# A change to a kernel

A Trainium2 kernel in raw Bass. Each change is traced through the code before it is run; then its result is given, and at the end why.

## The inputs

The reference program's inputs, by name, type and shape:

~~~text
x: float32 [1, 128, 128]
ctx_768: float32 [1, 2048, 96]
mask_BxS2_bk0: bool [1, 2048]
mask_BxS2_bf1: bool [1, 2048]
L0_xattn_Wq: float32 [128, 1024]
L0_xattn_Wk: float32 [96, 1024]
L0_xattn_Wv: float32 [96, 1024]
L0_xattn_Wo: float32 [1024, 128]
L0_xattn_bo: float32 [128]
L0_attn_Wa_w: float32 [32, 128]
L0_attn_Wa_b: float32 [32]
L0_attn_B_w: float32 [32, 128]
L0_attn_C_w: float32 [128, 32]
L0_attn_D_w: float32 [128, 128]
L0_ffn_gate_w: float32 [128, 8]
L0_ffn_gate_b: float32 [8]
L0_ffn_w1: float32 [8, 128, 512]
L0_ffn_b1: float32 [8, 512]
L0_ffn_w2: float32 [8, 512, 128]
L0_ffn_b2: float32 [8, 128]
L1_xattn_Wq: float32 [128, 128]
L1_xattn_bq: float32 [128]
L1_xattn_Wk: float32 [96, 128]
L1_xattn_bk: float32 [128]
L1_xattn_Wv: float32 [96, 128]
L1_xattn_bv: float32 [128]
L1_xattn_Wo: float32 [128, 128]
L1_xattn_bo: float32 [128]
L1_attn_in_proj_w: float32 [512, 128]
L1_attn_conv_w: float32 [256, 4]
L1_attn_conv_b: float32 [256]
L1_attn_x_proj_w: float32 [33, 256]
L1_attn_A_log: float32 [256, 16]
L1_attn_D_param: float32 [256]
L1_attn_dt_w: float32 [256, 1]
L1_attn_dt_b: float32 [256]
L1_attn_out_w: float32 [128, 256]
L1_attn_ln_g: float32 [256]
L1_attn_ln_b: float32 [256]
L1_ffn_gate_w: float32 [64, 128]
L1_ffn_gate_bias: float32 [64]
L1_ffn_eg_w: float32 [64, 64, 128]
L1_ffn_eu_w: float32 [64, 64, 128]
L1_ffn_ed_w: float32 [64, 128, 64]
L1_ffn_sg_w: float32 [128, 128]
L1_ffn_su_w: float32 [128, 128]
L1_ffn_sd_w: float32 [128, 128]
L2_xattn_ln_x_g: float32 [96]
L2_xattn_ln_x_b: float32 [96]
L2_xattn_ln_l_g: float32 [128]
L2_xattn_ln_l_b: float32 [128]
L2_xattn_qn_g: float32 [64]
L2_xattn_kn_g: float32 [64]
L2_xattn_Wq: float32 [128, 128]
L2_xattn_Wkv: float32 [256, 96]
L2_xattn_Wlkv: float32 [256, 128]
L2_xattn_Wo: float32 [128, 128]
L2_xattn_bo: float32 [128]
L2_attn_Wq: float32 [128, 128]
L2_attn_bq: float32 [128]
L2_attn_Wk: float32 [128, 128]
L2_attn_bk: float32 [128]
L2_attn_Wv: float32 [128, 128]
L2_attn_bv: float32 [128]
L2_attn_Wo: float32 [128, 128]
L2_attn_bo: float32 [128]
L2_ffn_router_w: float32 [32, 128]
L2_ffn_expert_weights: float32 [32, 128, 128]
L3_xattn_Wq: float32 [128, 128]
L3_xattn_Wk: float32 [96, 128]
L3_xattn_Wv: float32 [96, 128]
L3_xattn_Wo: float32 [128, 128]
L3_attn_Wq: float32 [128, 128]
L3_attn_Wk: float32 [128, 128]
L3_attn_Wv: float32 [128, 128]
L3_ffn_kernel: bfloat16 [128, 128]
L3_ffn_input_scale: float32 [1]
L3_ffn_kernel_scale: float32 [1]
L3_ffn_bias: bfloat16 [128]
~~~

## The kernel

This version passes the check below. Parts that the changes do not touch are left out, as marked.

~~~python
from contextlib import ExitStack
import concourse.bass as bass
from concourse import mybir
F32 = mybir.dt.float32
F32R = mybir.dt.float32r
BF16 = mybir.dt.bfloat16
FP8 = mybir.dt.float8e4
U8 = mybir.dt.uint8
ALU = mybir.AluOpType
ACT = mybir.ActivationFunctionType
AX = mybir.AxisListType
T = 128
D = 128
C = 96
S = 2048
NC = S // 128
# ... lines 17 to 47 left out
SPEC_L3 = [("wq", D, D), ("wk", C, D), ("wv", C, D), ("wo", D, D), ("sqT", D, D), ("skT", D, D), ("svT", D, D)]
def perceiver(nc, a, out):
    ctx = ExitStack()
    with ctx:
        sems = {}
        def sem(name):
            if name not in sems:
                sems[name] = ctx.enter_context(nc.semaphore(name))
            return sems[name]
# ... lines 57 to 62 left out
        ks_region = sb("ks_region", [128, 16384])
# ... lines 64 to 66 left out
        ctxT = sb("ctxT", [128, S])
# ... lines 68 to 71 left out
        with nc.sbuf_tensor("ctxR", [C, S], F32R) as ctxR, nc.sbuf_tensor("qkR", [C, H * T], F32R) as qkR:
            pass
        v3 = sb("v3", [128, NC, D])
# ... lines 75 to 112 left out
        scr = pbuf[:, :, :].rearrange("p a b -> p (a b)")
# ... lines 114 to 131 left out
        def bank(i, n=1):
            return ps[:, 512 * i:512 * (i + n)]
        k_scr = nc.dram_tensor("k_scr", [2, 3, D, S], BF16, kind="Internal").ap()
# ... lines 135 to 146 left out
        def pool_then(ins):
            chain["pool"] += 1
            ins.then_inc(sem("pool_step"), 1)
            nc.gpsimd.wait_ge(sem("pool_step"), chain["pool"])
        V, A, PE, G = nc.vector, nc.scalar, nc.tensor, nc.gpsimd
# ... lines 152 to 158 left out
            V.tensor_scalar(xn[:, :], x[:, :], mv[:, 0:1], rstd[:, :], ALU.subtract, ALU.mult)\
                .then_inc(sem("ln_xn"), 1)
            V.wait_ge(sem("ln_xn"), k + 1)
            if k == 6:
                return
            V.wait_ge(sem("ln_t"), turned(k))
            V.tensor_copy(xnT[:, :], bank(7)[:, 0:128]).then_inc(sem("ln_xnT"), 1)
        def norm_act(k):
            A.wait_ge(sem("ln_stats"), k + 1)
            act_then(A.activation(lnv[:, :], mv[:, 1:2], ACT.Ln, bias=eps[:, :]))
            A.activation(rstd[:, :], lnv[:, :], ACT.Exp, scale=-0.5).then_inc(sem("ln_rstd"), 1)
        def norm_pe(k):
            PE.wait_ge(sem("ln_xn"), k + 1)
            PE.transpose(bank(7)[:, 0:128], xn[:, :], ident[:, :]).then_inc(sem("ln_t"), 1)
            PE.wait_ge(sem("ln_xnT"), turned(k))
        def top_k(n, k, dst):
            width = n + 8 - k
            dve_then(V.memset(lw[:, n:width], SENT))
            dve_then(V.max(top[:, :], lw[:, 0:width]))
            dve_then(V.memset(top2[:, :], SENT))
            dve_then(V.tensor_copy(top2[:, 0:k], top[:, 0:k]))
            dve_then(V.match_replace(lr[:, 0:width], top2[:, :], lw[:, 0:width], TAKEN))
            dve_then(V.tensor_tensor(dst, lr[:, 0:n], lw[:, 0:n], ALU.not_equal))
        def split_dve(src, t1, t2, part):
            dve_then(V.tensor_copy(part(0), src))
            dve_then(V.tensor_tensor(t1, src, part(0), ALU.subtract))
            dve_then(V.tensor_copy(part(1), t1))
            dve_then(V.tensor_tensor(t2, t1, part(1), ALU.subtract))
        def load(eng, dst, src, group):
            eng.dma_start(dst, src).then_inc(sem("d_" + group), 16)
        kreg = [w32, r32]
        def kv_views(n):
            t = kreg[n]
            kt = t[:, 0:2048]
# ... lines 193 to 202 stand in the diff
            for i, c in enumerate(chunks):
                mm = PE.matmul(ps[:, 512 * first + 128 * i:512 * first + 128 * i + 128],
                               ctxT[0:C, 128 * c:128 * c + 128], wv, start=True, stop=True)
            mm.then_inc(sem("v_mm"), 1)
        V3_PARTS = (range(12, NC), range(0, 12))
        def values3_act(part, first):
            A.wait_ge(sem("v_mm"), 2 + part)
            c = V3_PARTS[part]
            A.activation(v3[:, c[0]:c[-1] + 1, :].rearrange("p c d -> p (c d)"),
                         ps[:, 512 * first:512 * first + 128 * len(c)], ACT.Copy).then_inc(sem("v_ev"), 1)
        def keys_act():
            kt, _, _ = kv_views(0)
            for j in range(4):
# ... lines 216 to 223 stand in the diff
            pool_then(G.tensor_copy(parts[:, 1, :], res))
            pool_then(G.tensor_tensor(kt, res, parts[:, 1, :], ALU.subtract))
            G.tensor_copy(parts[:, 2, :], kt).then_inc(sem("k_parts"), 1)
        def stack_keys_sync(n):
            _, _, parts = kv_views(n)
            sy = nc.sync
            sy.wait_ge(sem("k_parts"), n + 1)
            sy.dma_start(k_scr[n].rearrange("i p s -> p i s"), parts).then_inc(sem("d_kscr"), 16)
            sy.wait_ge(sem("d_kscr"), 16 * (n + 1))
            for r in range(9):
                src = k_scr[n, r % 3].rearrange("(h d) s -> d h s", h=H)
                if n == 1 and r == 0:
                    sy.wait_ge(sem("x2_done"), 1)
                sy.dma_start(KS[SHIFT + HD * r:SHIFT + HD * (r + 1), :, :], src).then_inc(sem("d_ks"), 16)
        def stack_queries_pe(n, j):
            PE.wait_ge(sem("q_parts"), n + 1)
            rows = slice(32 * j, 32 * j + 32)
            for hh in range(QH):
                for i in range(3):
                    at = 2 * 3 * HD - 3 * HD * i
                    mm = PE.matmul(bank(j)[0:KROWS, 128 * hh:128 * hh + 128], qsel[rows, hh, at:at + KROWS],
                                   qpart[rows, i, :], start=(i == 0), stop=(i == 2), tile_position=(32 * j, 0))
            mm.then_inc(sem("q_stack"), 1)
        def stack_queries_act(n):
            for j in range(4):
                A.wait_ge(sem("q_stack"), 4 * n + j + 1)
                A.activation(qs[0:KROWS, 512 * j:512 * j + 512], bank(j)[0:KROWS, :], ACT.Copy)\
                    .then_inc(sem("qs"), 1)
        def selection_dve():
            dve_then(V.tensor_reduce(sel32[:, :], identb[:, :].rearrange("p (g n) -> p n g", g=4)[:, 0:16, :],
                                     AX.X, ALU.max))
            dve_then(V.memset(qsel[:, :, :], 0.0))
            for r in range(3):
                at = SHIFT + 2 * 3 * HD + HD * r
# ... lines 258 to 262 left out
        P = [scr[:, 512 * i:512 * i + 512] for i in range(PBUFS)]
        num, den = scr[:, 2048:2560], scr[:, 2560:3072]
        E = v3[:, :, :].rearrange("p c d -> p (c d)")
# ... lines 266 to 293 left out
        def scores_pe(k, b):
# ... lines 295 to 299 left out
            if k == 0:
                mm = PE.matmul(bank(2 + b % 2), ctxT[0:C + H, 128 * c:128 * c + 128],
# ... lines 302 to 309 left out
        def products_pe(k, b):
# ... lines 311 to 322 left out
            else:
                v = v1 if k == 1 else v3
# ... lines 325 to 330 left out
        def core_pe(k, extra):
            for a in range(8):
# ... lines 333 to 337 left out
                if k == 0 and a % 2 == 1:
                    keys_pe(0, (a // 2,))
            if k == 0:
                PE.wait_ge(sem("k_ev"), 1)
# ... lines 342 to 496 left out
        q0T = scr[0:DH0, 0:2048]
        o0 = v1[:, :, :].rearrange("p c d -> p (c d)")[:, 0:H * C].rearrange("p (h c) -> p h c", h=H)
        oT = QK[0:C, :].rearrange("p (h q) -> p h q", h=H)
        vT = v3[0:DH0, :, :]
# ... lines 501 to 557 left out
        def x0_act():
            for g in range(4):
                A.wait_ge(sem("x0_qk"), g + 1)
                A.activation(QK[0:C, 512 * g:512 * g + 512], bank(4 + g)[0:C, :], ACT.Copy)\
# ... lines 562 to 597 left out
        def rec_pe():
# ... lines 599 to 603 left out
            values_pe(0, 3)
# ... lines 605 to 608 left out
        def rec_act():
# ... lines 610 to 614 left out
            A.activation(v1[:, :, :].rearrange("p c d -> p (c d)"), bank(3, 4), ACT.Copy).then_inc(sem("v_ev"), 1)
# ... lines 616 to 630 left out
        def moe0_pe():
# ... lines 632 to 636 left out
            def up(e):
                if e >= 2:
                    PE.wait_ge(sem("m0_relu"), e - 1)
                for c in range(4):
                    mm = PE.matmul(bank(e % 2)[:, 128 * c:128 * c + 128], w1_0[:, e, 128 * c:128 * c + 128],
                                   xnT[:, :], start=True, stop=True)
                mm.then_inc(sem("m0_up"), 1)
# ... lines 644 to 651 left out
            up(0)
            for e in range(8):
                if e + 1 < 8:
                    up(e + 1)
# ... lines 656 to 674 left out
        def normalise_context_pool():
            G.wait_ge(sem("ctx_rstd"), 1)
            c = ctx1[:, :, 0:C]
            pool_then(G.tensor_tensor(c, c, ctx_mv[:, :, 0:1].to_broadcast([128, NC, C]), ALU.subtract))
            G.tensor_tensor(c, c, ctx_rstd[:, :].unsqueeze(2).to_broadcast([128, NC, C]), ALU.mult)\
                .then_inc(sem("ctx_norm"), 1)
        def moe0_dve():
# ... lines 682 to 684 left out
            V.sem_inc(sem("m0_sel"), 1)
            stats = v3[:, 0, 0:6 * NC].rearrange("p (c i) -> p c i", c=NC)
            for e in range(8):
                for c in range(4 * (e % 4), 4 * (e % 4) + 4):
                    i = V.bn_stats(stats[:, c, :], ctx1[:, c, 0:C]) if e < 4 else \
                        V.bn_aggr(ctx_mv[:, c, :], stats[:, c, :])
                dve_then(i)
                V.wait_ge(sem("m0_down"), e + 1)
                V.scalar_tensor_tensor(x[:, :], bank(2 + e % 2)[:, 0:128], sel[:, e:e + 1], x[:, :],
                                       ALU.mult, ALU.add).then_inc(sem("m0_acc"), 1)
                V.wait_ge(sem("m0_acc"), e + 1)
            V.sem_inc(sem("ctx_stats"), 1)
            V.wait_ge(sem("m0_selT"), 1)
            V.tensor_copy(selT[:, :], bank(4)[0:8, 0:128]).then_inc(sem("m0_selTe"), 1)
            V.wait_ge(sem("m0_selT"), 2)
            dve_then(V.tensor_tensor(x[:, :], bank(5)[:, 0:128], x[:, :], ALU.add))
        KR = ks_region
        dA = KR[:, 0:4096].rearrange("p (c n t) -> p c n t", c=2, n=16)
        xB = KR[:, 4096:8192].rearrange("p (c n t) -> p c n t", c=2, n=16)
        hs = KR[:, 8192:12288].rearrange("p (c n t) -> p c n t", c=2, n=16)
        bc = KR[0:96, 12288:12416].bitcast(BF16)
        bc_rest = KR[0:96, 12800:13056]
        bc_w = KR[:, 12416:12800].rearrange("p (k c r i) -> p k c r i", k=2, c=2, r=3)
        mamba = pbuf[:, :, :].rearrange("p a b -> p (a b)")
        def mw(i):
            return mamba[:, 256 * i:256 * i + 256]
        xc, sz, t1, t2, dt_, z_, y_, yc = (mw(i) for i in range(8))
        dtrep = mw(8)
        xpad = mamba[:, 2304:2304 + 2 * (T + 3)].rearrange("p (c t) -> p c t", c=2)
        negA = sb("negA", [128, 32])
        def c2(ap):
            return ap.rearrange("p (c t) -> p c t", c=2)
        def mamba_pe():
            for c in range(4):
# ... lines 719 to 724 stand in the diff
            mm.then_inc(sem("mb_mm"), 1)
            PE.wait_ge(sem("mb_w"), 1)
            for k in range(2):
                for c in range(2):
                    mm = PE.matmul(bank(2)[0:96, 128 * k:128 * k + 128],
                                   bc_w[:, k, c, :, :].rearrange("p r i -> p (r i)"), c2(xc)[:, c, :],
                                   start=(c == 0), stop=(c == 1))
# ... lines 732 to 737 stand in the diff
                                   start=True, stop=True)
                mm.then_inc(sem("mb_mm"), 1)
            PE.wait_ge(sem("mb_dve"), 3)
            for c in range(2):
                mm = PE.matmul(bank(0)[:, 0:128], c256[:, :], c2(y_)[:, c, :], start=(c == 0), stop=(c == 1))
            mm.then_inc(sem("mb_mm"), 1)
            PE.wait_ge(sem("mb_dve"), 4)
            for c in range(2):
                mm = PE.matmul(bank(1)[:, 0:128], c256[:, :], c2(t1)[:, c, :], start=(c == 0), stop=(c == 1))
            mm.then_inc(sem("mb_mm"), 1)
            PE.wait_ge(sem("mb_dve"), 5)
            for c in range(2):
                mm = PE.matmul(bank(2)[:, 0:128], c2(yc)[:, c, :], w("l1", "outT")[:, 128 * c:128 * c + 128],
                               start=(c == 0), stop=(c == 1))
            mm.then_inc(sem("mb_mm"), 1)
        def sigmoid(dst, src, signal):
            act_then(A.activation(dst, src, ACT.Exp, scale=-1.0))
            act_then(A.activation(dst, dst, ACT.Ln, bias=one[:, :]))
            A.activation(dst, dst, ACT.Exp, scale=-1.0).then_inc(signal, 1)
        def mamba_act():
            A.wait_ge(sem("mb_mm"), 1)
            A.wait_ge(sem("mb_xin"), 1)
            A.activation(negA[:, :], w("l1", "alog"), ACT.Exp).then_inc(sem("mb_negA"), 1)
# ... lines 761 to 766 stand in the diff
            A.wait_ge(sem("mb_conv"), 3)
            for c in range(2):
                for n in range(16):
                    i = A.activation(dA[:, c, n, :], c2(dt_)[:, c, :], ACT.Exp,
                                     scale=negA[:, 16 * c + n:16 * c + n + 1])
                i.then_inc(sem("mb_act"), 1)
            A.wait_ge(sem("mb_mm"), 7)
            act_then(A.activation(r1[:, :], bank(1)[:, 0:128], ACT.Ln, bias=eps[:, :]))
            A.activation(r1[:, :], r1[:, :], ACT.Exp, scale=-0.5).then_inc(sem("mb_act"), 1)
        def mamba_dve():
            cw, cb = w("l1", "convw"), w("l1", "convb")
            dve_then(V.memset(xpad[:, :, 0:3], 0.0))
            V.wait_ge(sem("mb_mm"), 1)
            V.tensor_copy(xpad[:, :, 3:T + 3], bank(0)[:, 0:256].rearrange("p (c t) -> p c t", c=2))\
                .then_inc(sem("mb_xin"), 1)
            V.wait_ge(sem("mb_xin"), 1)
            for c in range(2):
                dve_then(V.tensor_scalar(c2(xc)[:, c, :], xpad[:, c, 0:T], cw[:, 4 * c:4 * c + 1], cb[:, c:c + 1],
                                         ALU.mult, ALU.add))
                for k in range(1, 4):
                    dve_then(V.scalar_tensor_tensor(c2(xc)[:, c, :], xpad[:, c, k:k + T],
                                                    cw[:, 4 * c + k:4 * c + k + 1], c2(xc)[:, c, :],
                                                    ALU.mult, ALU.add))
            V.sem_inc(sem("mb_conv"), 1)
            V.wait_ge(sem("mb_act"), 1)
            dve_then(V.tensor_tensor(sz, bank(0)[:, 256:512], sz, ALU.mult))
            dve_then(V.tensor_copy(c2(dtrep), c2(w("l1", "xpT"))[:, :, 0:1].to_broadcast([128, 2, 128])))
            V.wait_ge(sem("mb_negA"), 1)
            dve_then(V.tensor_scalar(negA[:, :], negA[:, :], -1.0, None, ALU.mult))
            V.wait_ge(sem("mb_act"), 2)
            V.tensor_tensor(xc, xc, t1, ALU.mult).then_inc(sem("mb_dve"), 1)
            V.wait_ge(sem("mb_dve"), 1)
            V.wait_ge(sem("mb_mm"), 2)
            for c in range(2):
# ... lines 801 to 803 left out
            V.sem_inc(sem("mb_conv"), 1)
# ... lines 805 to 813 left out
            V.sem_inc(sem("mb_conv"), 1)
# ... lines 815 to 831 left out
            V.sem_inc(sem("mb_dve"), 1)
# ... lines 833 to 838 left out
            for c in range(2):
                dve_then(V.tensor_scalar(c2(yc)[:, c, :], c2(yc)[:, c, :], w("l1", "lng")[:, c:c + 1],
                                         w("l1", "lnb")[:, c:c + 1], ALU.mult, ALU.add))
            V.tensor_tensor(yc, yc, sz, ALU.mult).then_inc(sem("mb_dve"), 1)
            V.wait_ge(sem("mb_mm"), 8)
            dve_then(V.tensor_tensor(x[:, :], bank(2)[:, 0:128], x[:, :], ALU.add))
        egT, euT = r32[:, 0:4096], r32[:, 4096:8192]
        edT = w32[:, 0:4096].rearrange("p (m n) -> p m n", m=32)
        shared_e, shared_h = scr[:, 2048:2176], scr[:, 2176:2304]
        def moe1_pe():
            PE.matmul(bank(6)[:, 128:192], xnT[:, :], w("l1", "gateT"), start=True, stop=True)\
                .then_inc(sem("m1_gate"), 1)
            PE.matmul(bank(4)[:, 0:128], w("l1", "sgT"), xnT[:, :], start=True, stop=True)
            PE.matmul(bank(5)[:, 0:128], w("l1", "suT"), xnT[:, :], start=True, stop=True)\
                .then_inc(sem("m1_up"), 1)
            PE.wait_ge(sem("d_eg"), 48)
            def up(u):
                b = 2 * (u % 2)
                for t, wt in ((0, egT), (1, euT)):
                    for m in range(4 * u, 4 * u + 4):
                        mm = PE.matmul(bank(b + t)[:, 128 * (m % 4):128 * (m % 4) + 128], wt[:, 128 * m:128 * m + 128],
                                       xnT[:, :], start=True, stop=True)
                mm.then_inc(sem("m1_up"), 1)
            def down(u):
                PE.wait_ge(sem("m1_h"), u + 2)
                for m in range(4 * u, 4 * u + 4):
                    mm = PE.matmul(bank(6)[:, 0:128], scr[:, 1024 + 512 * (u % 2) + 128 * (m % 4):
                                                        1152 + 512 * (u % 2) + 128 * (m % 4)], edT[:, m, :],
                                   start=False, stop=(m == 31), skip_group_check=True)
                mm.then_inc(sem("m1_down"), 1)
            up(0)
            up(1)
            PE.wait_ge(sem("m1_comb"), 1)
            PE.transpose(bank(7)[:, 0:128], att[:, :], ident[:, :]).then_inc(sem("m1_combT"), 1)
            PE.wait_ge(sem("m1_h"), 1)
# ... lines 874 to 883 stand in the diff
            down(7)
        def moe1_act():
            A.wait_ge(sem("m1_gate"), 1)
# ... lines 887 to 898 stand in the diff
            dve_then(V.tensor_scalar(lr[:, 0:64], lr[:, 0:64], 1.0, None, ALU.add))
            dve_then(V.reciprocal(lr[:, 0:64], lr[:, 0:64]))
            dve_then(V.tensor_tensor(sm[:, :], lr[:, 0:64], gbias[:, :], ALU.add))
            dve_then(V.tensor_reduce(lw[:, 0:8], sm[:, :].rearrange("p (g e) -> p g e", g=8), AX.X, ALU.max))
            top_k(8, 4, sel[:, 0:8])
            dve_then(V.tensor_tensor(sm[:, :].rearrange("p (g e) -> p g e", g=8),
                                     sm[:, :].rearrange("p (g e) -> p g e", g=8),
                                     sel[:, 0:8].unsqueeze(2).to_broadcast([128, 8, 8]), ALU.mult))
            dve_then(V.tensor_copy(lw[:, 0:64], sm[:, :]))
            top_k(64, 6, sel[:, :])
            dve_then(V.tensor_tensor(sm[:, :], sm[:, :], sel[:, :], ALU.mult))
            dve_then(V.tensor_reduce(sc1[:, :], sm[:, :], AX.X, ALU.add))
            dve_then(V.tensor_scalar(sc1[:, :], sc1[:, :], 1e-8, None, ALU.add))
            dve_then(V.reciprocal(sc1[:, :], sc1[:, :]))
            V.tensor_scalar(att[:, :].rearrange("p (i e) -> p i e", i=2),
                            sm[:, :].unsqueeze(1).to_broadcast([128, 2, 64]), sc1[:, :], None, ALU.mult)\
                .then_inc(sem("m1_comb"), 1)
            V.wait_ge(sem("m1_combT"), 1)
            dve_then(V.tensor_copy(attT[:, :], bank(7)[:, 0:128]))
            V.wait_ge(sem("m1_sig"), 2)
            dve_then(V.tensor_tensor(shared_e, bank(4)[:, 0:128], shared_e, ALU.mult))
            V.tensor_tensor(shared_h, bank(5)[:, 0:128], shared_e, ALU.mult).then_inc(sem("m1_h"), 1)
            for u in range(8):
                b = 2 * (u % 2)
                e = scr[:, 512 * (u % 2):512 * (u % 2) + 512]
                context_first_dve(u)
                V.wait_ge(sem("m1_sig"), u + 3)
                dve_then(V.tensor_tensor(e, bank(b), e, ALU.mult))
                dve_then(V.tensor_tensor(e, bank(b + 1), e, ALU.mult))
                if u >= 2:
                    V.wait_ge(sem("m1_down"), u - 1)
                V.tensor_tensor(scr[:, 1024 + 512 * (u % 2):1536 + 512 * (u % 2)]
                                .rearrange("p (m t) -> p m t", m=4),
                                e.rearrange("p (m t) -> p m t", m=4),
                                attT[:, :].unsqueeze(1).to_broadcast([128, 4, T]), ALU.mult)\
                    .then_inc(sem("m1_h"), 1)
                context_rest_dve(u)
            V.wait_ge(sem("m1_down"), 8)
            dve_then(V.tensor_tensor(x[:, :], bank(6)[:, 0:128], x[:, :], ALU.add))
        KL = S + T
        KQ = KL + T
        kq2 = KR[:, 0:KQ]
        aux = KR[:, 2304:2304 + KQ]
        vv = KR[:, 4608:4608 + 17 * D].rearrange("p (c d) -> p c d", c=17)
# ... lines 943 to 954 stand in the diff
            return slice(512 * j, 512 * j + n)
        def context_turn_pe(u):
            if u >= CJ:
                return
            if u == 0:
                PE.wait_ge(sem("ctx_norm"), 1)
            else:
                PE.wait_ge(sem("xa_ctx"), u)
            if u >= 3:
                PE.wait_ge(sem("xa_clamped"), u - 2)
            for c in range(4 * u, 4 * u + 4):
                mm = PE.transpose(bank(4)[0:C, 128 * (c % 4):128 * (c % 4) + 128], ctx1[:, c, 0:C], ident[:, :])
            mm.then_inc(sem("xa_turned"), 1)
        def context_keys_pe(u):
            j = u - 1
            if 0 <= j < CJ:
                PE.wait_ge(sem("xa_ctx"), j + 1)
                if j:
                    PE.wait_ge(sem("xa_key_out"), j)
                PE.matmul(bank(5), w("l2", "wkvT")[:, 0:128], xcn[:, chunk(j)], start=True, stop=True)\
                    .then_inc(sem("xa_key"), 1)
                if j:
                    PE.wait_ge(sem("xa_value_out"), j)
                for c in range(4 * j, 4 * j + 4):
                    mm = PE.matmul(bank(7)[:, 128 * (c % 4):128 * (c % 4) + 128], xcn[:, 128 * c:128 * c + 128],
                                   w("l2", "wkvT")[:, 128:256], start=True, stop=True)
                mm.then_inc(sem("xa_value"), 1)
            j = u - 2
            if 0 <= j < CJ:
                PE.wait_ge(sem("xa_key_square"), j + 1)
                PE.wait_ge(sem("xa_ctx"), min(u + 1, CJ))
                if j:
                    PE.wait_ge(sem("xa_clamped"), j)
                PE.matmul(bank(4), half64[:, :], aux[:, chunk(j)], start=True, stop=True)\
                    .then_inc(sem("xa_length"), 1)
        def context_act(u):
            if u < CJ:
                A.wait_ge(sem("xa_turned"), u + 1)
                A.activation(xcn[:, chunk(u)], bank(4)[0:C, :], ACT.Identity, bias=w("l2", "lxb"),
                             scale=w("l2", "lxg")).then_inc(sem("xa_ctx"), 1)
            j = u - 1
            if 0 <= j < CJ:
                A.wait_ge(sem("xa_key"), j + 1)
                A.activation(kq2[:, chunk(j)], bank(5), ACT.Copy).then_inc(sem("xa_key_out"), 1)
                A.wait_ge(sem("xa_key_out"), j + 1)
                A.activation(aux[:, chunk(j)], kq2[:, chunk(j)], ACT.Square).then_inc(sem("xa_key_square"), 1)
            j = u - 2
            if 0 <= j < CJ:
                A.wait_ge(sem("xa_clamped"), j + 1)
                act_then(A.activation(aux[:, chunk(j)], aux[:, chunk(j)], ACT.Ln))
                A.activation(aux[:, chunk(j)], aux[:, chunk(j)], ACT.Exp, scale=-0.5)\
                    .then_inc(sem("xa_key_rstd"), 1)
        def context_first_dve(u):
            j = u - 3
            if 0 <= j < CJ:
                V.wait_ge(sem("xa_key_rstd"), j + 1)
                V.scalar_tensor_tensor(kq2[:, chunk(j)], kq2[:, chunk(j)], w("l2", "kng"), aux[:, chunk(j)],
                                       ALU.mult, ALU.mult)
        def context_rest_dve(u):
            j = u - 1
            if 0 <= j < CJ:
                V.wait_ge(sem("xa_value"), j + 1)
                V.tensor_copy(vv[:, 4 * j:4 * j + 4, :].rearrange("p c d -> p (c d)"), bank(7))\
                    .then_inc(sem("xa_value_out"), 1)
            j = u - 2
            if 0 <= j < CJ:
                V.wait_ge(sem("xa_length"), j + 1)
                V.tensor_scalar(aux[:, chunk(j)], bank(4), 1e-16, None, ALU.max).then_inc(sem("xa_clamped"), 1)
        SJ = 5
        def x2_scores_pe(h, j):
            n = min(512, KL - 512 * j)
            PE.matmul(bank(j)[:, 0:n], qm[:, h, :], kq2[:, chunk(j, n)], start=True, stop=False)
            return PE.matmul(bank(j)[:, 0:n], onesb, mrow[:, chunk(j, n)], start=False, stop=True)
        def x2_turn_pe(h, i):
            PE.wait_ge(sem("x2_exp"), SJ * h + i + 1)
            if i >= 2 or h == 1:
                PE.wait_ge(sem("x2_te"), SJ * h + i - 1)
            if h == 1 and i == 1:
                PE.wait_ge(sem("x2_te"), SJ)
            for c in range(4 * i, min(4 * i + 4, 17)):
                mm = PE.transpose(bank(5 + i % 2)[:, 128 * (c % 4):128 * (c % 4) + 128],
                                  pp[:, 128 * c:128 * c + 128], ident[:, :])
            mm.then_inc(sem("x2_t"), 1)
        def x2_products_pe(h):
            for c in range(17):
                if c % 4 == 0:
                    PE.wait_ge(sem("x2_te"), SJ * h + c // 4 + 1)
                mm = PE.matmul(bank(7)[:, 128 * h:128 * h + 128], ppT[:, c, :], vv[:, c, :],
# ... lines 1043 to 1063 stand in the diff
                mm = x2_scores_pe(0, j)
            mm.then_inc(sem("x2_s"), 1)
            PE.wait_ge(sem("v_ev"), 2)
            values_pe(1, 5, V3_PARTS[1])
            PE.wait_ge(sem("v_ev"), 3)
            for j in range(SJ):
                PE.wait_ge(sem("x2_exp"), j + 1)
                mm = x2_scores_pe(1, j)
                if j == SJ - 1:
                    mm.then_inc(sem("x2_s"), 1)
                x2_turn_pe(0, j)
            x2_products_pe(0)
            for j in range(SJ):
                x2_turn_pe(1, j)
            x2_products_pe(1)
            PE.wait_ge(sem("x2_dve"), 5)
            PE.transpose(bank(0)[:, 0:128], att[:, :], ident[:, :]).then_inc(sem("x2_mm"), 1)
            PE.wait_ge(sem("x2_dve"), 6)
            PE.matmul(bank(1)[:, 0:128], attT[:, :], w("l2", "woT"), start=True, stop=False)
            PE.matmul(bank(1)[:, 0:128], ones[0:1, :], w("l2", "bo"), start=False, stop=True)\
                .then_inc(sem("x2_mm"), 1)
        def x2_act():
            A.wait_ge(sem("x2_ls"), 1)
            act_then(A.activation(lnv[:, :], mv[:, 1:2], ACT.Ln, bias=eps[:, :]))
            A.activation(rstd[:, :], lnv[:, :], ACT.Exp, scale=-0.5).then_inc(sem("x2_r"), 1)
            A.wait_ge(sem("x2_lat"), 1)
            A.activation(aux[:, S:KQ], kq2[:, S:KQ], ACT.Square).then_inc(sem("x2_square"), 1)
# ... lines 1091 to 1096 stand in the diff
                A.wait_ge(sem("x2_m"), h + 1)
                for j in range(SJ):
                    n = min(512, KL - 512 * j)
                    if h == 1:
                        A.wait_ge(sem("x2_t"), j + 1)
                    A.activation(pp[:, chunk(j, n)], bank(j)[:, 0:n], ACT.Exp, bias=nm[:, h:h + 1],
                                 accum_out=sums[:, SJ * h + j:SJ * h + j + 1]).then_inc(sem("x2_exp"), 1)
        def x2_dve():
            dve_then(V.bn_stats(st[:, :], xn[:, :]))
            V.bn_aggr(mv[:, :], st[:, :]).then_inc(sem("x2_ls"), 1)
            V.wait_ge(sem("x2_r"), 1)
            V.wait_ge(sem("x2_ls"), 1)
            V.tensor_scalar(att[:, :], xn[:, :], mv[:, 0:1], rstd[:, :], ALU.subtract, ALU.mult)\
                .then_inc(sem("x2_dve"), 1)
            V.wait_ge(sem("x2_mm"), 1)
            V.tensor_scalar(lnT, bank(4)[:, 0:128], w("l2", "llg"), w("l2", "llb"), ALU.mult, ALU.add)\
                .then_inc(sem("x2_dve"), 1)
# ... lines 1114 to 1122 stand in the diff
            dve_then(V.scalar_tensor_tensor(kq2[:, S:KL], kq2[:, S:KL], w("l2", "kng"), aux[:, S:KL],
                                            ALU.mult, ALU.mult))
            dve_then(V.scalar_tensor_tensor(kq2[:, KL:KQ], kq2[:, KL:KQ], w("l2", "qng"), aux[:, KL:KQ],
                                            ALU.mult, ALU.mult))
            for h in range(2):
# ... lines 1128 to 1133 stand in the diff
                V.tensor_reduce(nm[:, h:h + 1], ps[:, 0:KL], AX.X, ALU.max, negate=True).then_inc(sem("x2_m"), 1)
            largest(0)
            for h in range(2):
                for i in range(SJ):
                    V.wait_ge(sem("x2_t"), SJ * h + i + 1)
                    if h == 1 and i == 0:
                        V.wait_ge(sem("x2_mm"), 4)
                    n = min(4, 17 - 4 * i)
                    V.tensor_copy(ppT[:, 4 * i:4 * i + n, :].rearrange("p c q -> p (c q)"),
                                  bank(5 + i % 2)[:, 0:128 * n]).then_inc(sem("x2_te"), 1)
                if h == 0:
                    largest(1)
                V.wait_ge(sem("x2_mm"), 4 + h)
                V.wait_ge(sem("x2_exp"), SJ * h + SJ)
                dve_then(V.tensor_reduce(sc1[:, :], sums[:, SJ * h:SJ * h + SJ], AX.X, ALU.add))
                dve_then(V.reciprocal(sc1[:, :], sc1[:, :]))
                V.tensor_scalar(att[:, 64 * h:64 * h + 64], bank(7)[:, 192 * h:192 * h + 64], sc1[:, :], None,
                                ALU.mult).then_inc(sem("x2_dve"), 1)
            V.wait_ge(sem("x2_mm"), 6)
            V.tensor_copy(attT[:, :], bank(0)[:, 0:128]).then_inc(sem("x2_dve"), 1)
            V.wait_ge(sem("x2_mm"), 7)
            dve_then(V.tensor_tensor(x[:, :], bank(1)[:, 0:128], x[:, :], ALU.add))
        fk, fq, ve, fe = (l2s[:, 512 + 256 * i:768 + 256 * i] for i in range(4))
        kvm = l2s[:, 1536:1536 + 144]
        def lin_pe():
            PE.matmul(bank(0)[:, 0:128], w("l2", "aq"), xnT[:, :], start=True, stop=True)
            PE.matmul(bank(1)[:, 0:128], xnT[:, :], w("l2", "ak"), start=True, stop=False)
            PE.matmul(bank(1)[:, 0:128], ones[0:1, :], w("l2", "abk"), start=False, stop=True)\
                .then_inc(sem("li_mm"), 1)
            PE.matmul(bank(2)[:, 0:128], xnT[:, :], w("l2", "av"), start=True, stop=False)
            PE.matmul(bank(2)[:, 0:128], ones[0:1, :], w("l2", "abv"), start=False, stop=True)\
                .then_inc(sem("li_mm"), 1)
            PE.wait_ge(sem("li_dve"), 3)
            PE.matmul(bank(3)[:, 0:129], fk[:, 0:128], ve[:, 0:129], start=True, stop=True)\
                .then_inc(sem("li_mm"), 1)
# ... lines 1169 to 1247 left out
        q3 = l2s[:, 0:128]
        v3s = l2s[:, 128:128 + H * (HD + 1)].rearrange("p (h d) -> p h d", h=H)
# ... lines 1250 to 1275 left out
        def self_act():
            for g in range(4):
                A.wait_ge(sem("sa_less"), g + 1)
                A.activation(s3[:, chunk(g)], s3[:, chunk(g)], ACT.Exp).then_inc(sem("sa_exp"), 1)
                if g:
                    A.wait_ge(sem("sa_t"), g)
                    A.activation(p3T[:, chunk(g - 1)], bank(g - 1), ACT.Copy).then_inc(sem("sa_te"), 1)
            A.wait_ge(sem("sa_t"), 4)
            A.activation(p3T[:, chunk(3)], bank(3), ACT.Copy).then_inc(sem("sa_te"), 1)
# ... lines 1285 to 1349 left out
        def fp8_dve():
# ... lines 1351 to 1353 left out
            V.sem_inc(sem("f_q"), 1)
# ... lines 1355 to 1361 left out
        mrow3h = mrow3.unsqueeze(1).to_broadcast([1, H, S])
        @block.sync
        def _(sy):
            load(sy, x[:, :], a["x"], "x")
            load(sy, ctxT[0:C, :], a["ctxT"], "ctxT")
# ... lines 1367 to 1390 left out
            load(sy, mask3u, a["mask3"].to_broadcast([128, S]), "m3")
# ... lines 1392 to 1400 left out
        def _(g):
            pool_then(G.memset(ident[:, :], 0.0))
            pool_then(G.affine_select(out=ident[:, :], in_=ident[:, :], compare_op=ALU.not_equal, fill=1.0,
                                      base=0, pattern=[[-1, 128]], channel_multiplier=1))
            pool_then(G.memset(one[:, :], 1.0))
            pool_then(G.memset(eps[:, :], EPS))
            G.sem_inc(sem("consts"), 1)
            pool_then(G.memset(identb[:, :], 0.0))
            pool_then(G.affine_select(out=identb[:, :], in_=identb[:, :], compare_op=ALU.not_equal, fill=1.0,
                                      base=0, pattern=[[-1, 128]], channel_multiplier=1))
            pool_then(G.memset(ones[:, :], 1.0))
            pool_then(G.memset(c96[:, :], 1.0 / C))
            pool_then(G.memset(c256[:, :], 1.0 / 256))
            pool_then(G.memset(ctx1[:, :, C:C + 1], 1.0))
            pool_then(G.memset(ctxT[C:128, :], 1.0))
            pool_then(G.memset(nmx[:, :], 0.0))
            pool_then(G.memset(nclamp[:, :], -CLAMP))
            pool_then(G.memset(npart[:, :, :], 0.0))
            pool_then(G.memset(m16[:, :], 0.0))
            for b in (0, 16, 32, 96):
                pool_then(G.affine_select(out=m16[:, :], in_=m16[:, :], compare_op=ALU.not_equal, fill=1.0,
                                          base=-b, pattern=[[-1, H]], channel_multiplier=1))
            for t, wd, n, v, inner in ((m8, HD, H, 1.0, 1), (mh, 64, 2, 1.0, 1), (half64, 64, 2, 1.0 / 64, 64)):
                pool_then(G.memset(t[:, :], v))
                view = t[:, :].rearrange("p (h i) -> p h i", h=n)
                pool_then(G.affine_select(out=view, in_=view, compare_op=ALU.is_ge, fill=0.0, base=0,
                                          pattern=[[-wd, n], [0, inner]], channel_multiplier=1))
                pool_then(G.affine_select(out=view, in_=view, compare_op=ALU.is_ge, fill=0.0, base=wd - 1,
                                          pattern=[[wd, n], [0, inner]], channel_multiplier=-1))
            G.sem_inc(sem("consts"), 1)
            pool_then(G.memset(ks_region[0:SHIFT, :], TWO_ONES))
            G.sem_inc(sem("ks_ones"), 1)
            split_keys_pool(0)
            normalise_context_pool()
            G.wait_ge(sem("n_att"), 1)
            pool_then(G.memset(KR[:, 12416:12800], 0.0))
            for k in range(2):
                pool_then(G.tensor_copy(bc_w[:, k, :, :, 0:16],
# ... lines 1439 to 1444 stand in the diff
            G.sem_inc(sem("x2_mask"), 1)
            split_keys_pool(1)
            G.wait_ge(sem("x2_done"), 1)
            pool_then(G.memset(ks_region[0:SHIFT, :], TWO_ONES))
            G.sem_inc(sem("ks_ones"), 1)
        @block.scalar
        def _(act):
            A.preload_act_table_set("natural_log_exp_and_others")
            A.wait_ge(sem("consts"), 1)
            norm_act(0)
            A.wait_ge(sem("d_ctx"), 16)
            x0_act()
            norm_act(1)
            rec_act()
            norm_act(2)
            moe0_act()
            norm_act(3)
            context_rstd_act()
            narrow_act(0)
            norm_act(4)
            mamba_act()
            norm_act(5)
            moe1_act()
            norm_act(6)
            x2_act()
            norm_act(7)
            lin_act()
            norm_act(8)
            moe2_act()
            norm_act(9)
            narrow_act(1)
            norm_act(10)
            self_act()
            norm_act(11)
        @block.vector
        def _(dve):
            V.wait_ge(sem("consts"), 1)
            V.wait_ge(sem("d_x"), 16)
            norm_dve(0)
            V.wait_ge(sem("d_ctxT"), 16)
            V.tensor_copy(ctxR[:, :], ctxT[0:C, :]).then_inc(sem("ctxR"), 1)
            x0_dve()
            V.sem_inc(sem("x0_done"), 1)
# ... lines 1488 to 1496 left out
            V.sem_inc(sem("mamba_done"), 1)
# ... lines 1498 to 1500 left out
            V.sem_inc(sem("moe1_done"), 1)
            norm_dve(6)
            x2_dve()
            V.sem_inc(sem("x2_done"), 1)
# ... lines 1505 to 1515 left out
        def _(pe):
# ... lines 1517 to 1534 left out
            PE.wait_ge(sem("moe1_done"), 1)
# ... lines 1536 to 1554 left out
def kernel(**inputs):
# ... lines 1556 to 1563 left out
    ar = {
        "x": i["x"].reshape(T, D),
        "ctx": i["ctx_768"].reshape(S, C),
        "ctxT": i["ctx_768"].reshape(S, C).T,
# ... lines 1568 to 1600 left out
        "pack_l3": _packed(np, SPEC_L3, {
            "wq": i["L3_xattn_Wq"], "wk": i["L3_xattn_Wk"], "wv": i["L3_xattn_Wv"], "wo": i["L3_xattn_Wo"],
# ... lines 1603 to 1614 left out
        "mask2": i["mask_BxS2_bk0"].reshape(1, S),
        "mask3": i["mask_BxS2_bf1"].reshape(1, S),
# ... lines 1617 to 1627 left out
~~~

## The check

Each version is built for the chip and then run in the instruction-level simulator with its race detector on. The run must end, and the outputs must be finite and agree with the reference within bounds. A version can fail by a data race, a semaphore race, a deadlock, NaN or inf, wrong values, a read of memory that it has not written, or a refusal by the build. The simulator fills memory that was never written with NaN and refuses most reads of bytes that still belong to an earlier tile.

## Change 1, to the kernel above

~~~diff
--- before.py
+++ after.py
@@ -193,10 +193,10 @@
             res = t[:, 2048:4096]
             parts = t[:, 4096:7168].bitcast(BF16).rearrange("p (i s) -> p i s", i=3)
             return kt, res, parts
-        def keys_pe(n, chunks=range(4)):
+        def keys_pe(n, chunks=range(4), first=0):
             wk = w("ctx", "wk1") if n == 0 else w("l3", "wk")
             for j in chunks:
-                PE.matmul(bank(j), wk, ctxT[0:C, 512 * j:512 * j + 512], start=True, stop=True)\
+                PE.matmul(bank(first + j), wk, ctxT[0:C, 512 * j:512 * j + 512], start=True, stop=True)\
                     .then_inc(sem("k_mm"), 1)
         def values_pe(n, first, chunks=range(NC)):
             wv = w("ctx", "wv1") if n == 0 else w("l3", "wv")
@@ -216,8 +216,22 @@
                 A.wait_ge(sem("k_mm"), j + 1)
                 i = A.activation(kt[:, 512 * j:512 * j + 512], bank(j), ACT.Identity, bias=w("ctx", "bk1"))
             i.then_inc(sem("k_ev"), 1)
+        def keys3_act():
+            for j in range(4):
+                A.wait_ge(sem("k_mm"), 4 + j + 1)
+                i = A.activation(kt3[:, 512 * j:512 * j + 512], bank(4 + j), ACT.Copy)
+            i.then_inc(sem("k_ev"), 1)
+        def mask_keys3_pool():
+            mask = v3[:, :, :].rearrange("p c d -> p (c d)")
+            G.wait_ge(sem("d_m3"), 16)
+            pool_then(G.tensor_copy(mask, mask3u))
+            G.wait_ge(sem("k_ev"), 2)
+            pool_then(G.tensor_tensor(kt3, kt3, mask, ALU.mult))
+            G.sem_inc(sem("k3_masked"), 1)
         def split_keys_pool(n):
             kt, res, parts = kv_views(n)
+            if n == 1:
+                kt = kt3
             G.wait_ge(sem("k_ev"), n + 1)
             pool_then(G.tensor_copy(parts[:, 0, :], kt))
             pool_then(G.tensor_tensor(res, kt, parts[:, 0, :], ALU.subtract))
@@ -719,6 +733,7 @@
                 mm = PE.matmul(bank(0)[:, 128 * c:128 * c + 128], w("l1", "inT")[:, 128 * c:128 * c + 128],
                                xnT[:, :], start=True, stop=True)
             mm.then_inc(sem("mb_mm"), 1)
+            keys_pe(1, first=4)
             PE.wait_ge(sem("mb_dve"), 1)
             for c in range(2):
                 mm = PE.matmul(bank(1)[:, 0:128], c2(dtrep)[:, c, :], c2(xc)[:, c, :], start=(c == 0), stop=(c == 1))
@@ -732,6 +747,8 @@
             mm.then_inc(sem("mb_mm"), 1)
             PE.wait_ge(sem("mb_dve"), 2)
             for k in range(2):
+                if k == 1:
+                    PE.wait_ge(sem("k_ev"), 2)
                 for n in range(16):
                     mm = PE.matmul(bank(4 * k + n // 4)[:, 128 * (n % 4):128 * (n % 4) + 128],
                                    sel32[0:96, n:n + 1].to_broadcast([96, 128]), bc[:, 128 * k:128 * k + 128],
@@ -761,6 +778,7 @@
             sigmoid(sz, bank(0)[:, 256:512], sem("mb_act"))
             A.wait_ge(sem("mb_conv"), 1)
             sigmoid(t1, xc, sem("mb_act"))
+            keys3_act()
             A.wait_ge(sem("mb_conv"), 2)
             act_then(A.activation(t2, t1, ACT.Exp))
             A.activation(t2, t2, ACT.Ln, bias=one[:, :]).then_inc(sem("mb_act"), 1)
@@ -874,10 +892,10 @@
             PE.matmul(bank(6)[:, 0:128], shared_h, w("l1", "sdT"), start=True, stop=False,
                       skip_group_check=True)
             for u in range(8):
-                if u >= 2:
-                    PE.wait_ge(sem("m1_h"), u)
-                    up(u)
                 context_turn_pe(u)
+                if 1 <= u < 7:
+                    PE.wait_ge(sem("m1_h"), u + 1)
+                    up(u + 1)
                 if u >= 1:
                     down(u - 1)
                 context_keys_pe(u)
@@ -887,12 +905,14 @@
             A.activation(lr[:, 0:64], bank(6)[:, 128:192], ACT.Exp, scale=-1.0).then_inc(sem("m1_sig"), 1)
             A.wait_ge(sem("m1_up"), 1)
             sigmoid(shared_e, bank(4)[:, 0:128], sem("m1_sig"))
-            for u in range(8):
-                A.wait_ge(sem("m1_up"), u + 2)
-                if u >= 2:
-                    A.wait_ge(sem("m1_h"), u)
-                sigmoid(scr[:, 512 * (u % 2):512 * (u % 2) + 512], bank(2 * (u % 2)), sem("m1_sig"))
-                context_act(u)
+            for u in range(9):
+                if u < 8:
+                    A.wait_ge(sem("m1_up"), u + 2)
+                    if u >= 2:
+                        A.wait_ge(sem("m1_h"), u)
+                    sigmoid(scr[:, 512 * (u % 2):512 * (u % 2) + 512], bank(2 * (u % 2)), sem("m1_sig"))
+                if u:
+                    context_act(u - 1)
         def moe1_dve():
             V.wait_ge(sem("m1_sig"), 1)
             V.wait_ge(sem("d_gb"), 16)
@@ -943,12 +963,13 @@
         pp = KR[:, 6784:6784 + KL]
         ppT = KR[:, 8960:8960 + 17 * D].rearrange("p (c q) -> p c q", c=17)
         xcn = KR[0:C, 11136:13184]
-        mrow = KR[0:1, 13184:13184 + KL // 2].bitcast(BF16)
+        kt3 = KR[:, 13312:13312 + S]
         onesb = ones[0:1, :].bitcast(BF16).rearrange("p (n i) -> p n i", i=2)[:, :, 1]
         mask3u = KR[:, 15872:15872 + 512].bitcast(U8)
         sums = rec
         mrow8 = KR[0:1, 15360:15360 + 512].bitcast(U8)
         l2s = pbuf[:, :, :].rearrange("p a b -> p (a b)")
+        mrow = l2s[0:1, 1024:1024 + KL // 2].bitcast(BF16)
         lnT, qm = l2s[:, 0:128], l2s[:, 128:384].rearrange("p (h q) -> p h q", h=2)
         CJ = 4
         def chunk(j, n=512):
@@ -1043,21 +1064,17 @@
                                start=(c == 0), stop=(c == 16))
             mm.then_inc(sem("x2_mm"), 1)
         def x2_pe():
-            keys_pe(1, (0, 1))
+            values_pe(1, 7, V3_PARTS[0])
             PE.wait_ge(sem("x2_dve"), 1)
             PE.transpose(bank(4)[:, 0:128], att[:, :], ident[:, :]).then_inc(sem("x2_mm"), 1)
-            keys_pe(1, (2,))
             PE.wait_ge(sem("x2_dve"), 2)
             PE.matmul(bank(4)[:, 128:256], w("l2", "wlT")[:, 0:128], lnT, start=True, stop=True)
             PE.matmul(bank(4)[:, 256:384], w("l2", "wqT"), lnT, start=True, stop=True)
             PE.matmul(bank(4)[:, 384:512], lnT, w("l2", "wlT")[:, 128:256], start=True, stop=True)\
                 .then_inc(sem("x2_mm"), 1)
-            keys_pe(1, (3,))
             PE.wait_ge(sem("x2_square"), 1)
             PE.matmul(bank(5)[:, 0:256], half64[:, :], aux[:, S:KQ], start=True, stop=True)\
                 .then_inc(sem("x2_mm"), 1)
-            values_pe(1, 7, V3_PARTS[0])
-            PE.wait_ge(sem("k_ev"), 2)
             PE.wait_ge(sem("x2_mask"), 1)
             PE.wait_ge(sem("x2_dve"), 3)
             for j in range(SJ):
@@ -1091,6 +1108,7 @@
             A.wait_ge(sem("x2_lat"), 2)
             act_then(A.activation(aux[:, S:KQ], aux[:, S:KQ], ACT.Ln))
             A.activation(aux[:, S:KQ], aux[:, S:KQ], ACT.Exp, scale=-0.5).then_inc(sem("x2_r"), 1)
+            A.wait_ge(sem("k3_masked"), 1)
             values3_act(0, 7)
             values3_act(1, 5)
             for h in range(2):
@@ -1114,9 +1132,6 @@
             V.wait_ge(sem("x2_mm"), 2)
             V.tensor_copy(kq2[:, S:KQ], bank(4)[:, 128:384]).then_inc(sem("x2_lat"), 1)
             dve_then(V.tensor_copy(vv[:, 16, :], bank(4)[:, 384:512]))
-            V.wait_ge(sem("d_m3"), 16)
-            V.wait_ge(sem("k_mm"), 8)
-            V.tensor_tensor(kv_views(1)[0], bank(0, 4), mask3u, ALU.mult).then_inc(sem("k_ev"), 1)
             V.wait_ge(sem("x2_mm"), 3)
             V.tensor_scalar(aux[:, S:KQ], bank(5)[:, 0:256], 1e-16, None, ALU.max).then_inc(sem("x2_lat"), 1)
             V.wait_ge(sem("x2_r"), 2)
@@ -1128,6 +1143,7 @@
                 dve_then(V.tensor_scalar(qm[:, h, :], kq2[:, KL:KQ], mh[:, h:h + 1], 64 ** -0.5,
                                          ALU.mult, ALU.mult))
             V.sem_inc(sem("x2_dve"), 1)
+            V.wait_ge(sem("d_m3"), 16)
             V.tensor_scalar(mrow3, mask3u[0:1, :], -1.0, BIG, ALU.add, ALU.mult).then_inc(sem("mrow3"), 1)
             def largest(h):
                 V.wait_ge(sem("x2_s"), h + 1)
@@ -1439,6 +1455,8 @@
                                         c2(w("l1", "xpT"))[:, :, 1 + 16 * k:17 + 16 * k].unsqueeze(2)
                                         .to_broadcast([128, 2, 3, 16])))
             G.sem_inc(sem("mb_w"), 1)
+            mask_keys3_pool()
+            G.wait_ge(sem("moe1_done"), 1)
             G.wait_ge(sem("d_m8"), 16)
             pool_then(G.memset(mrow[:, S:KL], 0.0))
             pool_then(G.tensor_scalar(mrow[:, 0:S], mrow8, -1.0, BIG, ALU.add, ALU.mult))
~~~

### Trace

1. The hunks in order.
- keys_pe takes `first`, which shifts its PSUM bank.
- keys3_act evacuates banks 4-7 to kt3. mask_keys3_pool uses v3, mask3u, kt3, k_ev and k3_masked. split_keys_pool(1) reads kt3.
- mamba_pe gains `keys_pe(1, first=4)` and a k_ev wait before k=1. mamba_act gains keys3_act.
- moe1_pe issues up(u+1) after context_turn_pe(u). moe1_act delays context_act by one trip.
- kt3 is KR 13312:15360, and mrow moves to l2s 1024:2112.
- x2_pe loses the keys and the k_ev wait, and its first values move to the front. x2_act gains the k3_masked wait.
- x2_dve loses the masked multiply and moves its d_m3 wait.
- Pool gains the masking and a moe1_done wait.

2. Names and sizes. Is kt3 defined for the closures? They run from the engine blocks, which come after the assignment, and mrow stands after `l2s = pbuf[...]`. S=2048 gives kt3 columns 13312 to 15360, where mrow8 begins; mask3u begins at 15872. In mamba the printed KR views end at 13056 (bc_rest). In moe1 and x2 the last one, xcn, ends at 13184. The old mrow started at 13184 and would have overlapped kt3, which the move removes.

3. Mamba banks. keys_pe writes banks 4,5,6,7 and raises k_mm to 5,6,7,8 (keys 0 gave 4). The first mamba matmul uses bank 0; the next use banks 1 and 2. Could the earlier user of bank 7, the norm transpose, still be read? norm_pe waits `sem("ln_xnT"), turned(k)`, so V's copy has finished. keys3_act waits k_mm 4+j+1 and reads bank 4+j, so PE is one bank ahead and never in ACT's bank. In the selection loop k=0 writes banks 0-3 and k=1 writes banks 4-7. `PE.wait_ge(sem("k_ev"), 2)` holds k=1 until ACT's last copy. ACT is strict FIFO by the Trainium skill's PSUM page, and the increment is on the fourth activation.

4. Can that wait hang? keys3_act sits after sigmoid(t1), which needs mb_conv 1; V reaches that from mb_mm 1 and mb_xin alone. PE's keys precede its mb_dve 1 wait. ACT then goes on to mb_conv 2. No cycle forms.

5. Operands of the keys. ctxT was read at x2 in the old code and is read earlier here; no printed line writes it in between. `w("l3", "wk")` is now read in mamba. Its load and PE's wait for it lie in left-out lines, so this one cannot be closed from the page.

6. Pool masking. Pool passes n_att and the bc_w copies, then waits d_m3, copies mask3u (uint8) into v3 as fp32, waits k_ev 2, and multiplies kt3 in place. All are SBUF operands, as the Trainium skill requires for GpSimd. pool_then waits out each step. v3's earlier printed uses, x0's vT, moe0's stats and the narrow layer's E, precede n_att in layer order; the n_att increment itself is left out. Next writer: values3_act, now behind `A.wait_ge(sem("k3_masked"), 1)`. That increment follows the waited multiply, which read the mask.

7. Does split_keys_pool(1) start too early, now that k_ev 2 arrives in mamba? It writes r32 2048:7168, which holds egT and euT during moe1. `G.wait_ge(sem("moe1_done"), 1)` stands earlier in Pool's stream, and moe1_done follows V's wait for m1_down 8, so PE has read r32. The third subtraction writes kt3 and the last copy reads kt3, both through the rebound kt. stack_keys_sync(1) overwrites KS only after k_parts 2 and x2_done.

8. mrow in pbuf. Moe1 uses scr 0:2304, overlapping 1024:2112. V's last write and PE's last down precede moe1_done, and Pool writes afterwards. In x2, lnT and qm lie in 0:384. lin's ve begins at 1024 but runs after x2, whose scores have consumed mrow. mrow3's address is left out; it is written in x2. PE still waits x2_mask before the scores.

9. Moe1 start. After up(0), up(1), m1_up=3 and the shared product waits m1_h 1.
- PE u=0: turn(0), xa_turned 1. ACT trip 0: sigmoid, no context.
- ACT trip 1: m1_up 3, sigmoid, context_act(0), xa_ctx 1.
- PE u=1: turn(1) waits xa_ctx 1; m1_h 2 from V's u=0; up(2), m1_up 4; down(0); key 0 and value 0.
- ACT trip 2: needs m1_up 4 and m1_h 2, then context_act(1): xa_ctx 2, key_out 1, square 1.
- V u=1: rest waits xa_value 1, present.

10. Middle trips. PE u=2: turn(2) on xa_ctx 2; up(3) on m1_h 3, m1_up 5; keys(2) needs xa_ctx 2, key_out 1, value_out 1, square 1, then xa_ctx min(3,4)=3. The last is from context_act(2), in ACT trip 3. That trip waits m1_up 5 and m1_h 3, both already met, and sets xa_ctx 3 before its wait for xa_clamped 1. PE then gives xa_length 1 and V's rest(2) clamps. V u=2 needs m1_sig 5 (ACT trip 2) and m1_down 1 (PE u=1).
PE u=3: turn(3) needs xa_ctx 3 and xa_clamped 1; up(4) needs m1_h 4, incremented before rest(2); length 1 needs xa_ctx 4 from ACT trip 4, which needs m1_up 6, already issued. V u=3 needs key_rstd 1 from context_act(2). No wait points forward.

11. Last trips. PE u=5 computes length 3 after square 4 from context_act(4) in ACT trip 5. context_act(5) in trip 6 gives key_rstd 4, which V takes at u=6. up(7) is issued at u=6 on m1_h 7; down(7) needs m1_h 9. ACT trip 8 does context_act(7), which is empty. up(u+1) still waits for V to finish the same bank pair: up(2) on m1_h 2. Bank 4 alternates turn and length behind xa_ctx and xa_clamped.

12. x2. values_pe part 0 puts four chunks in bank 7 and v_mm becomes 2; moe1's bank 7 reads are done at `PE.wait_ge(sem("moe1_done"), 1)`. Part 1 in banks 5-7 waits v_ev 2; ACT's copy of bank 7 is then finished, and ACT had passed x2_lat 2, V's read of bank 5. The removed k_ev wait protected banks 0-3, which no longer hold keys. Bank 4 is guarded by x2_dve 3. V's mrow3 still has a d_m3 wait just before it.

13. Weighing. The printed dependencies close and arithmetic is unchanged: key product, mask, three-part split. The riskiest new access is the early key product in banks 4-7, closed on the PSUM side by the k_ev 2 wait before k=1. The arrival of the l3 weights by mamba and the exact place of n_att remain unseen; if one failed, a data race would come first. The forecast is a pass.

Verdict before the run: it passes the check (chance of passing: 77 in 100).

### Result

The version failed with a data race.

~~~text
RaceCondition: Single-core race (core 0)
WRITE(ks_region) without proper synchronization with prior op READ(ks_region) which is Pool instruction #53, but this WRITE is only synchronized with Pool instructions through #52.
Prior Instruction I-230 :  PL TensorCopy wait:S[pool_step]>=45 out=[dt.bfloat16@r32_set+12288:[[16384, 128], [1, 2048]]] in=[dt.float32@ks_region_set+13312:[[16384, 128], [1, 2048]]]  update:S[k_parts]++1
Current Instruction I-232 :  PL Memset wait:S[x2_done]>=1 out=[dt.float32@ks_region_set:[[16384, 48], [1, 16384]]] mode=Const constant=1065369472  update:S[pool_step]++1
~~~

## Trying a fix

The message names two Pool instructions. The prior one, I-230, Pool #53, is the last copy of `split_keys_pool(1)`: it reads ks_region columns 13312 to 15360 and increments k_parts. The current one, I-232, is the memset of `ks_region[0:SHIFT, :]`, which writes all 16384 columns on 48 partitions. The line `kt = kt3` moved that read from r32 into ks_region. The copy is not wrapped in `pool_then`, and `G.wait_ge(sem("x2_done"), 1)` follows Vector work, not this copy, so Pool is ordered only through #52. A repair can make Pool wait for the copy before the memset. k_parts stands at 2 once both splits have ended, and waiting there leaves its count for `stack_keys_sync(1)` unchanged. The first split reads w32, and no printed Pool line then overwrites it.

~~~diff
--- before.py
+++ after.py
@@ -1463,4 +1463,5 @@
             G.sem_inc(sem("x2_mask"), 1)
             split_keys_pool(1)
+            G.wait_ge(sem("k_parts"), 2)
             G.wait_ge(sem("x2_done"), 1)
             pool_then(G.memset(ks_region[0:SHIFT, :], TWO_ONES))
~~~

The new wait is met by the completion of Pool #53 itself, so the memset is ordered after its read of kt3. Pool made both k_parts increments earlier in its own stream, so the wait cannot deadlock and no count changes. The remaining risk is a second fault behind this one, likely in left-out lines that use pbuf, v3 or r32 after x2. Most of x2's accesses precede the memset, so a pass is expected. Chance of passing: 88 in 100.

The patched version passed the check.

The run confirms that the added wait orders the memset after the copy for the checker, and that no second fault lay behind it; the patched version was not run on a chip. The patch cures the fault the message names by adding the missing order. It keeps all of the change and gives up at most an overlap of that copy with the memset.

## Why change 1 failed

The deciding rule is the message's own: Pool program order alone does not order a write after an earlier Pool read. Before the change `kt` came from `kv_views(1)`, in `r32`, disjoint from the memset.

By the Trainium skill's GPSIMD page, a core begins an instruction after finishing its share of the previous one. Both operands start at partition 0, so each core overwrites only partitions it has finished reading. By that account only the checker objects; not run on a chip.

The trace in hindsight. Step 7 went wrong. It noted that "the last copy reads kt3, both through the rebound kt", then checked only `stack_keys_sync(1)` as a later writer of that memory. It did not look at Pool's next lines, a wait on `x2_done` and a memset of every column of `ks_region` on partitions below `SHIFT`.

Step 7 also miscounts: `split_keys_pool` has two subtractions, and it is the second that writes kt3. The slip does not bear on the race.

Step 2 compared kt3's columns with mamba, moe1 and x2 views but omitted that full-width memset.

Three printed facts would have shown the race before the run: the last copy increments `k_parts` outside `pool_then`, no Pool wait on `k_parts` is printed, and `kt3 = KR[:, 13312:13312 + S]` with `KR = ks_region` gives the overlap. Step 13's "The printed dependencies close" was therefore false. It named the key product in PSUM as the riskiest access, and its conditional data race concerned other places. The patched version supplies the wait that these facts call for.

To carry over. When an operand of a Pool helper is moved into another buffer, check the helper's last, unwaited instruction against every later Pool write to that buffer that no wait separates from it, including whole-buffer memsets. A semaphore from another engine orders the pair only if its chain depends on that last instruction, on a later Pool compute instruction or on a later Pool drain.
